# Residual MLP with layer norms and weights gathered by token group

A Trainium2 kernel in Tile, and a series of changes to it. Each change is traced through the code, then its result is given.

The kernel sorts the tokens by one of `NG` = 15 groups and works through `NW` = 16 windows of 512 tokens; the shapes give `NC` = `NJ` = `Q` = 4, `D` = 512, `NQ` = 64 and `B` = 16. A section before the windows uses the pool `prep` to build index tables, condition rows and one weight matrix per group, and computes extra rows for tiles that hold more than one group. Per window, GpSimd gathers rows of `x` and of the tables, ScalarE and VectorE normalize and transpose them, and TensorE sums the blocks X, V and H into PSUM tiles of tag `p1`. `hidden`, `layer2`, `last_a` and `last_b` finish the window, and `put_out` scatters it to `out`. Tile orders accesses to the same tile and hands out the slots of each tag, while `tc.manual_schedule()` leaves each engine's instructions in the order in which the code writes them.

## The inputs

The reference program's inputs, by name, type and shape:

~~~text
x: float32 [16, 512, 512]
itok_BxS_0_999: int32 [16, 512]
itok_BxS_0_4: int32 [16, 512]
cond_512: float32 [16, 256]
cond_64: float32 [16, 64]
fside_Bx32_0: float32 [16, 32]
mask_BxS_ik0: int32 [16, 512]
L0_cond_pw_g: float32 [500, 512]
L0_cond_pw_b: float32 [500, 512]
L0_cond_cp_g: float32 [5, 512]
L0_cond_cp_b: float32 [5, 512]
L0_cond_tm_g: float32 [5, 512]
L0_cond_tm_b: float32 [5, 512]
L0_cond_ms_g: float32 [3, 512]
L0_cond_ms_b: float32 [3, 512]
L0_cond_mem_W1: float32 [256, 512]
L0_cond_mem_b1: float32 [512]
L0_cond_mem_W2: float32 [512, 512]
L0_cond_mem_b2: float32 [512]
L0_cond_mem_g: float32 [512]
L0_cond_mem_be: float32 [512]
L0_cond_noi_W1: float32 [64, 512]
L0_cond_noi_b1: float32 [512]
L0_cond_noi_W2: float32 [512, 512]
L0_cond_noi_b2: float32 [512]
L0_cond_noi_g: float32 [512]
L0_cond_noi_be: float32 [512]
L0_cond_res_W1: float32 [32, 512]
L0_cond_res_b1: float32 [512]
L0_cond_res_W2: float32 [512, 512]
L0_cond_res_b2: float32 [512]
L0_cond_res_g: float32 [512]
L0_cond_res_be: float32 [512]
L0_cond_int_W1: float32 [3072, 512]
L0_cond_int_b1: float32 [512]
L0_cond_int_W2: float32 [512, 512]
L0_cond_int_b2: float32 [512]
L0_cond_int_g: float32 [512]
L0_cond_int_be: float32 [512]
L0_cond_aw: float32 [6]
~~~

## The kernel

This version passes the check below.

~~~python
from contextlib import ExitStack
import concourse.bass as bass
import concourse.tile as tile
from concourse import mybir
from concourse.masks import make_identity
from concourse._compat import with_exitstack
F32 = mybir.dt.float32
I32 = mybir.dt.int32
AF = mybir.ActivationFunctionType
ALU = mybir.AluOpType
AX = mybir.AxisListType
P = 128
EPS = 1e-5
@with_exitstack
def kernel_body(ctx: ExitStack, tc: tile.TileContext, a: dict, out: bass.AP):
    nc = tc.nc
    B, S, D = a["x"].shape
    NT = B * S
    NJ = S // P
    NC = D // P
    NW = NT // S
    Q = 4
    L = P // Q
    NR5 = a["tm_bT"].shape[1]
    NR3 = a["ms_g"].shape[0]
    NR = NR5 + NR3
    NG = NR5 * NR3
    NB1 = NG * B
    x_rows = a["x"].rearrange("b s d -> (b s) d")
    out_rows = out.rearrange("b s d -> (b s) d")
    const = ctx.enter_context(tc.tile_pool(name="const", bufs=1))
    catp = ctx.enter_context(tc.tile_pool(name="catp", bufs=1))
    gp = ctx.enter_context(tc.tile_pool(name="gp", bufs=3))
    xnp = ctx.enter_context(tc.tile_pool(name="xnp", bufs=2))
    small = ctx.enter_context(tc.tile_pool(name="small", bufs=4))
    ps_1 = ctx.enter_context(tc.tile_pool(name="ps_1", bufs=4, space=bass.MemoryType.PSUM))
    ps_2 = ctx.enter_context(tc.tile_pool(name="ps_2", bufs=4, space=bass.MemoryType.PSUM))
    dram = ctx.enter_context(tc.tile_pool(name="dram", bufs=1, space=bass.MemoryType.DRAM))
    pair_w = dram.tile([NG * P, NC * D], F32, name="pair_w")
    cp_rows = dram.tile([NR5, D], F32, name="cp_rows")
    nc.sync.dma_start(cp_rows[:, :], a["ct"][:, :D])
    rows_1 = dram.tile([NB1, D], F32, name="rows_1")
    rows_2 = dram.tile([NB1 + (NG - 1) * P, D], F32, name="rows_2")
    wx_ = const.tile([P, NC, D], F32, name="wx_")
    wh_ = const.tile([P, NC, D], F32, name="wh_")
    w2 = const.tile([P, NC, D], F32, name="w2")
    vs = [const.tile([P, NC, D], F32, name=f"vs{k}") for k in range(3)]
    xbs = [const.tile([P, NJ, D], F32, name=f"xbs{k}") for k in range(3)]
    rows = const.tile([P, 3, D], F32, name="rows")
    ident = const.tile([P, P], F32, name="ident")
    make_identity(nc, ident)
    mhalf = const.tile([P, NJ], F32, name="mhalf")
    nc.gpsimd.memset(mhalf, -0.5)
    tok = const.tile([P, NJ, NW], I32, name="tok")
    i_pw = const.tile([P, NJ, NW], I32, name="i_pw")
    i_cp = const.tile([P, NJ, NW], I32, name="i_cp")
    prim = const.tile([P, NJ, NW], F32, name="prim")
    i_add = const.tile([P, Q, NW], I32, name="i_add")
    i_w = const.tile([P, Q, NW], I32, name="i_w")
    def gather(dst, table, idx, **kw):
        nc.gpsimd.indirect_dma_start(dst, None, table, bass.IndirectOffsetOnAxis(ap=idx, axis=0), **kw)
    def stats(mv, k, src, p, tag):
        st = small.tile([P, 6], F32, tag="st", name="st" + tag, bufs=8)
        nc.vector.bn_stats(st[:p], src)
        nc.vector.bn_aggr(mv[:p, k, :], st[:p])
    def inv_std(mv, n, p, tag):
        ve = small.tile([P, n], F32, tag="ve" + tag, name="ve" + tag)
        nc.vector.tensor_scalar_add(ve[:p], mv[:p, :, 1], EPS)
        rs = small.tile([P, n], F32, tag="rs" + tag, name="rs" + tag)
        nc.gpsimd.tensor_tensor(rs[:p], ve[:p], mhalf[:p, :n], ALU.pow)
        return rs
    def neg_mean(mv, rs, n, tag):
        nm = small.tile([P, n], F32, tag="nm" + tag, name="nm" + tag)
        nc.vector.scalar_tensor_tensor(nm, mv[:, :, 0], -1.0, rs, ALU.mult, ALU.mult)
        return nm
    def rot_tile(blk, name):
        return catp.tile([P, Q, NC, NJ, L], F32, tag=f"rot{blk}", name=name)
    def turn(rot, j, src):
        nc.vector.transpose(rot[:, :, :, j, :].rearrange("p q c t -> p c q t"),
                            src.rearrange("p (c q t) -> p c q t", c=NC, q=Q))
    def spread(rot, blk, name, queues=(nc.sync,)):
        cat = catp.tile([P, Q, NC, P], F32, tag=f"cat{blk}", name=name)
        for q in range(Q):
            for g in range(Q):
                queues[(q * Q + g) % len(queues)].dma_start(cat[q * L : (q + 1) * L, g].rearrange("p c t -> p (c t)"),
                                  rot[g * L : (g + 1) * L, q].rearrange("p c j t -> p (c j t)"))
        return cat
    def gather_x(st):
        w = st["w"]
        st["xb"] = xb = xbs[(w + 2) % 3]
        for j in range(NJ):
            gather(xb[:, j, :], x_rows, tok[:, j, w : w + 1])
    def gather_h(st, j):
        w = st["w"]
        pw = gp.tile([P, 2 * D], F32, tag="pw", name=f"pw{w}_{j}")
        gather(pw, a["pw"], i_pw[:, j, w : w + 1])
        cp = gp.tile([P, D], F32, tag="cp", name=f"cp{w}_{j}")
        gather(cp, cp_rows[:, :], i_cp[:, j, w : w + 1])
        st["g", j] = pw, cp
    mats = {}
    def gather_w(t):
        w, g = divmod(t, Q)
        mats[t] = v = v03 if t == 3 else vs[t % 3]
        gather(v.rearrange("p c f -> p (c f)"), pair_w[:, :], i_w[:, g, w : w + 1],
               bounds_check=NG * P - 1, oob_is_err=False)
    def gather_add(st, g):
        w = st["w"]
        st["add", g] = t = gp.tile([P, D], F32, tag="add", name=f"add{w}_{g}", bufs=4)
        gather(t, rows_2[:, :], i_add[:, g, w : w + 1])
    def x_stats(st):
        w = st["w"]
        mv = small.tile([P, NJ, 2], F32, tag="mvx", name="mvx", bufs=2)
        for j in range(NJ):
            stats(mv, j, st["xb"][:, j, :], P, "x")
        st["rs"] = inv_std(mv, NJ, P, "x")
        st["nm"] = neg_mean(mv, st["rs"], NJ, "x")
        for k in ("rs", "nm"):
            st["m" + k] = m = small.tile([P, NJ], F32, tag="m" + k, name="m" + k)
            nc.vector.tensor_mul(m, st[k], prim[:, :, w])
    def norm(st, j, rs, nm, tag):
        t = xnp.tile([P, D], F32, tag=tag, name=f"{tag}{st['w']}_{j}")
        nc.scalar.activation(t, st["xb"][:, j, :], AF.Identity, bias=st[nm][:, j : j + 1],
                             scale=st[rs][:, j : j + 1])
        return t
    def turn_x(st, j):
        if j == 0:
            st["rX"] = rot_tile("X", f"rX{st['w']}")
        turn(st["rX"], j, st["xb"][:, j, :])
    def turn_v(st, j):
        if j == 0:
            st["rV"] = rot_tile("V", f"rV{st['w']}")
        turn(st["rV"], j, norm(st, j, "mrs", "mnm", "xm"))
    def front_a(st, j):
        pw, _ = st["g", j]
        xn = norm(st, j, "rs", "nm", "xn")
        nc.vector.tensor_mul(pw[:, :D], xn, pw[:, :D])
        nc.vector.tensor_add(pw[:, :D], pw[:, :D], pw[:, D:])
        mv = small.tile([P, 1, 2], F32, tag="mvh", name="mvh")
        stats(mv, 0, pw[:, :D], P, "h")
        st["hs", j] = mv, inv_std(mv, 1, P, "h")
    def front_b(st, j):
        if j == 0:
            st["rH"] = rot_tile("H", f"rH{st['w']}")
        pw, cp = st.pop(("g", j))
        mv, rs = st.pop(("hs", j))
        nm = neg_mean(mv, rs, 1, "h")
        nc.scalar.activation(pw[:, :D], pw[:, :D], AF.Identity, bias=nm, scale=rs)
        nc.vector.tensor_mul(pw[:, :D], pw[:, :D], cp)
        turn(st["rH"], j, pw[:, :D])
    def shift_x(st, j):
        nc.gpsimd.tensor_add(st["xb"][:, j, :], st["xb"][:, j, :], rows[:, 2, :])
    def layer1(st, blk, g):
        if blk == "X":
            st["p1", g] = ps_1.tile([P, D], F32, tag="p1", name=f"p1_{st['w']}_{g}")
        wt = {"X": wx_, "V": mats.get(st["w"] * Q + g), "H": wh_}[blk]
        for c in range(NC):
            nc.tensor.matmul(st["p1", g], st["c" + blk][:, g, c, :], wt[:, c, :],
                             start=(blk == "X" and c == 0), stop=(blk == "H" and c == NC - 1))
    def hidden(st, g):
        t = st["add", g]
        nc.vector.tensor_add(t, st["p1", g], t)
        nc.scalar.activation(t, t, AF.Silu)
    def turn_z(st, g):
        if g == 0:
            st["rZ"] = rot_tile("Z", f"rZ{st['w']}")
        turn(st["rZ"], g, st["add", g])
    def layer2(st, j):
        st["p2", j] = p2 = ps_2.tile([P, D], F32, tag="p2", name=f"p2_{st['w']}_{j}")
        for c in range(NC):
            nc.tensor.matmul(p2, st["cZ"][:, j, c, :], w2[:, c, :], start=(c == 0), stop=(c == NC - 1))
    def last_a(st, j):
        if j == 0:
            st["mvy"] = small.tile([P, NJ, 2], F32, tag="mvy", name="mvy", bufs=2)
            st["y"] = yp.tile([P, NJ, D], F32, tag="y", name=f"y{st['w']}")
        y = st["y"][:, j, :]
        nc.vector.tensor_add(y, st["p2", j], rows[:, 0, :])
        stats(st["mvy"], j, y, P, "y")
    def last_b(st, j):
        if j == 0:
            st["rsy"] = inv_std(st["mvy"], NJ, P, "y")
        y = st["y"][:, j, :]
        nc.vector.scalar_tensor_tensor(y, y, st["mvy"][:, j, 0:1], rows[:, 1, :], ALU.subtract, ALU.mult)
        nc.vector.scalar_tensor_tensor(y, y, st["rsy"][:, j : j + 1], st["xb"][:, j, :], ALU.mult, ALU.add)
    def put_out(st, j):
        w = st["w"]
        nc.gpsimd.indirect_dma_start(out_rows, bass.IndirectOffsetOnAxis(ap=tok[:, j, w : w + 1], axis=0),
                                     st["y"][:, j, :], None)
    yp = ctx.enter_context(tc.tile_pool(name="yp", bufs=1))
    ctx.enter_context(tc.manual_schedule())
    prep_stack = ExitStack()
    prep = prep_stack.enter_context(tc.tile_pool(name="prep", bufs=1))
    NQ = B * NJ
    PW = (a["pw"].shape[0] - 1).bit_length()
    def flat_cat(blk, name):
        return catp.tile([P, Q, NC, P], F32, tag=f"cat{blk}", name=name).rearrange("p g c t -> p g (c t)")
    def flat_rot(blk, name):
        return rot_tile(blk, name).rearrange("p q c j t -> p q (c j t)")
    def w1_block(k):
        return a["int_W1"][k * D : (k + 1) * D].rearrange("(c p) n -> p c n", p=P)
    idx = prep.tile([P, 3, NQ], I32, name="idx")
    for k, nm in enumerate(("idx_c", "idx_m", "idx_pw")):
        nc.sync.dma_start(idx[:, k, :], a[nm])
    aw = prep.tile([P, 6], F32, name="aw")
    nc.scalar.dma_start(aw, a["aw"].partition_broadcast(P))
    tg = gp.tile([P, D], F32, tag="cp", name="tg")[:NR]
    nc.scalar.dma_start(tg[:NR5], a["ct"][:, D:])
    nc.scalar.dma_start(tg[NR5:], a["ms_g"])
    ws = yp.tile([P, NC, D], F32, tag="y", name="ws")
    nc.sync.dma_start(ws, w1_block(5))
    wt = v03 = flat_cat("Z", "wt")
    nc.sync.dma_start(wt, w1_block(1))
    stT, w1s = [], []
    at = 0
    for nm in ("mem", "noi", "res"):
        k = a[nm + "T"].shape[0]
        kk = min(k, P)
        n = k // kk
        t = prep.tile([kk, n, B], F32, name="stT" + nm)
        nc.scalar.dma_start(t, a[nm + "T"].rearrange("(c p) b -> p c b", p=kk))
        stT.append(t)
        t = xbs[2][:kk, at : at + n, :]
        at += n
        nc.scalar.dma_start(t, a[nm + "_W1"].rearrange("(c p) f -> p c f", p=kk))
        w1s.append(t)
    b1c = prep.tile([P, 4, NC], F32, name="b1c")
    nc.scalar.dma_start(b1c, a["b1c"])
    vr = gp.tile([P, D], F32, tag="cp", name="vr")[:9]
    nc.scalar.dma_start(vr, a["vecs"][:9])
    rb2 = xnp.tile([P, D], F32, tag="xm", name="rb2")
    for s in range(3):
        nc.scalar.dma_start(rb2[s * L : (s + 1) * L], a["vecs"][3 * s].partition_broadcast(L))
    w2s = [flat_rot("H", "w2smem"), flat_cat("H", "w2snoi"), w2]
    for t, nm in zip(w2s, ("mem", "noi", "res")):
        nc.sync.dma_start(t, a[nm + "_W2"].rearrange("(c p) f -> p c f", p=P))
    tabs = prep.tile([P, 3, NC, L], F32, name="tabs")
    nc.vector.memset(tabs, 0.0)
    for k, (nm, lo, hi) in enumerate((("tm_bT", 0, NR5), ("ms_bT", NR5, NR), ("cp_bT", 0, NR5))):
        nc.sync.dma_start(tabs[:, k, :, lo:hi], a[nm].rearrange("(c p) r -> p c r", p=P))
    w1x = [flat_cat("V", "w1x0"), flat_rot("V", "w1x1"), xbs[1]]
    for s in range(3):
        nc.sync.dma_start(w1x[s], w1_block(2 + s))
    nc.sync.dma_start(wh_, w1_block(0))
    nc.sync.dma_start(rows, a["vecs"][9:12].partition_broadcast(P))
    def iota(name, shape, pattern, base=0, step=0):
        t = prep.tile([P] + shape, F32, name=name)
        nc.gpsimd.iota(t, pattern, base=base, channel_multiplier=step, allow_small_or_imprecise_dtypes=True)
        return t
    i_col = iota("i_col", [P], [[1, P]])
    i_row = iota("i_row", [1], [[0, 1]], step=1)
    i_grp = iota("i_grp", [NG], [[1, NG]])
    i_two = iota("i_two", [2, NQ], [[0, 2], [1, NQ]])
    vals = prep.tile([P, 2, NQ], F32, name="vals")
    nc.gpsimd.iota(vals[:, 0].rearrange("p (b j) -> p b j", b=B), [[S, B], [1, NJ]], base=0,
                   channel_multiplier=NJ, allow_small_or_imprecise_dtypes=True)
    h1 = prep.tile([P, NC, 3, L], F32, name="h1")
    nc.gpsimd.memset(h1, 0.0)
    inq = prep.tile([P, 1], F32, name="inq")
    for q in range(Q):
        nc.gpsimd.iota(inq[q * L : (q + 1) * L], [[0, 1]], base=0, channel_multiplier=1,
                       allow_small_or_imprecise_dtypes=True)
    cc = prep.tile([P, NB1], F32, name="cc")
    i_batch = [[0, NR3], [0, NR5], [1, B]]
    i_c = [[0, NR3], [1, NR5], [0, B]]
    i_m = [[1, NR3], [0, NR5], [0, B]]
    def fill_cc(pattern, base):
        nc.gpsimd.iota(cc.rearrange("p (m c b) -> p m c b", m=NR3, c=NR5), pattern, base=base,
                       channel_multiplier=0, allow_small_or_imprecise_dtypes=True)
    fill_cc(i_batch, 0)
    tri = prep.tile([P, P], F32, name="tri")
    nc.vector.tensor_scalar(tri, i_col, i_row, None, ALU.is_gt)
    ones = prep.tile([P, P], F32, name="ones")
    nc.vector.memset(ones, 1.0)
    first = prep.tile([P, P], F32, name="first")
    nc.vector.tensor_scalar(first, ones, i_row, 0.0, ALU.mult, ALU.is_equal)
    n_x = prep.tile([P, Q, Q], F32, name="n_x")
    nc.vector.memset(n_x, 0.0)
    there = prep.tile([P, Q, NW], F32, name="there")
    nc.vector.memset(there, 0.0)
    upto = prep.tile([P, NG + 1], F32, name="upto")
    nc.vector.memset(upto[:, :1], 0.0)
    mx = prep.tile([P, 1], F32, name="mx")
    nc.vector.tensor_reduce(mx, aw, AX.X, ALU.max)
    nmx = prep.tile([P, 1], F32, name="nmx")
    nc.vector.tensor_scalar_mul(nmx, mx, -1.0)
    ex = prep.tile([P, 6], F32, name="ex")
    nc.scalar.activation(ex, aw, AF.Exp, bias=nmx)
    cmp_ = prep.tile([P, 3, NQ], F32, name="cmp_")
    nc.vector.tensor_copy(cmp_, idx)
    grp = prep.tile([P, 1, NQ], F32, name="grp")
    nc.vector.scalar_tensor_tensor(grp[:, 0, :], cmp_[:, 1, :], float(NR5), cmp_[:, 0, :], ALU.mult, ALU.add)
    of_grp, run, tmp = [t.rearrange("p c f -> p (c f)")[:, : NG * NQ] for t in vs]
    def by_grp(t):
        return t.rearrange("p (g q) -> p g q", g=NG)
    nc.vector.tensor_tensor(by_grp(of_grp), grp.to_broadcast([P, NG, NQ]),
                            i_grp.unsqueeze(2).to_broadcast([P, NG, NQ]), ALU.is_equal)
    nc.vector.tensor_tensor_scan(run, of_grp, of_grp, 0.0, ALU.add, ALU.max)
    nc.vector.tensor_copy(upto[:, 1:], by_grp(run)[:, :, NQ - 1])
    cnt = prep.tile([P, NG], F32, name="cnt")
    nc.vector.tensor_sub(cnt, upto[:, 1:], upto[:, :NG])
    pc = ps_2.tile([P, 2, NG], F32, tag="p2", name="pc")
    nc.tensor.matmul(pc[:, 0, :], tri, cnt, start=True, stop=True)
    nc.tensor.matmul(pc[:, 1, :], ones, cnt, start=True, stop=True)
    nc.vector.scalar_tensor_tensor(vals[:, 1], grp[:, 0], float(1 << PW), cmp_[:, 2], ALU.mult, ALU.add)
    sm = prep.tile([P, 1], F32, name="sm")
    nc.vector.tensor_reduce(sm, ex, AX.X, ALU.add)
    rsm = prep.tile([P, 1], F32, name="rsm")
    nc.vector.reciprocal(rsm, sm)
    wx = prep.tile([P, 6], F32, name="wx")
    nc.vector.tensor_scalar_mul(wx, ex, rsm)
    tot = prep.tile([P, NG], F32, name="tot")
    nc.vector.tensor_copy(tot, pc[:, 1, :])
    ends = prep.tile([P, NG], F32, name="ends")
    nc.vector.tensor_tensor_scan(ends, tot, tot, 0.0, ALU.add, ALU.max)
    begs = prep.tile([P, NG], F32, name="begs")
    nc.vector.tensor_sub(begs, ends, tot)
    base = prep.tile([P, NG], F32, name="base")
    nc.vector.tensor_sub(base, pc[:, 0, :], upto[:, :NG])
    nc.vector.scalar_tensor_tensor(base, base, -1.0, begs, ALU.add, ALU.add)
    nc.vector.tensor_tensor(by_grp(tmp), by_grp(run), base.unsqueeze(2).to_broadcast([P, NG, NQ]), ALU.add)
    nc.vector.tensor_mul(tmp, tmp, of_grp)
    pos = prep.tile([P, NQ], F32, name="pos")
    nc.vector.tensor_reduce(pos, tmp.rearrange("p (g q) -> p q g", g=NG), AX.X, ALU.add)
    def row_col(pos, n, tag):
        pi = prep.tile([P, n], I32, name="pi" + tag)
        nc.vector.tensor_copy(pi, pos)
        t = prep.tile([P, 3, n], I32, name="rc" + tag)
        nc.vector.tensor_scalar(t[:, 0], pi, P - 1, None, ALU.bitwise_and)
        sh = (P * Q).bit_length() - 1
        up = NW.bit_length() - 1
        lo = P.bit_length() - 1
        nc.vector.tensor_scalar(t[:, 1], pi, lo - up, (Q - 1) << up, ALU.logical_shift_right, ALU.bitwise_and)
        nc.vector.tensor_scalar(t[:, 2], pi, sh, None, ALU.logical_shift_right)
        f = prep.tile([P, 3, n], F32, name="rf" + tag)
        nc.vector.tensor_copy(f, t)
        nc.vector.tensor_add(f[:, 1], f[:, 1], f[:, 2])
        return f[:, 0], f[:, 1]
    prow, pcol = row_col(pos, NQ, "t")
    pg = ps_1.tile([P, NC, NR], F32, tag="p1", name="pg")
    for c in range(NC):
        nc.tensor.transpose(pg[:, c], tg[:, c * P : (c + 1) * P], ident[:NR, :NR])
    pv = ps_1.tile([P, NC, 3, 3], F32, tag="p1", name="pv")
    for c in range(NC):
        nc.tensor.transpose(pv[:, c].rearrange("p s v -> p (s v)"), vr[:, c * P : (c + 1) * P], ident[:9, :9])
    for s in range(3):
        n = stT[s].shape[1]
        ph = ps_2.tile([P, NC, B], F32, tag="p2", name=f"ph{s}")
        for c in range(NC):
            for k in range(n):
                nc.tensor.matmul(ph[:, c, :], w1s[s][:, k, c * P : (c + 1) * P], stT[s][:, k, :],
                                 start=(k == 0), stop=(k == n - 1))
        for c in range(NC):
            nc.scalar.activation(h1[:, c, s, :B], ph[:, c, :], AF.Silu, bias=b1c[:, s, c : c + 1])
    pn = ps_2.tile([P, 2, NQ], F32, tag="p2", name="pn")
    U = 4
    for q0 in range(0, NQ, U):
        oh = gp.tile([P, U, 2, P], F32, tag="pw", name=f"oh{q0}")
        for u in range(U):
            q = q0 + u
            nc.vector.tensor_scalar(oh[:, u, 0], i_col, prow[:, q : q + 1], None, ALU.is_equal)
            nc.vector.scalar_tensor_tensor(oh[:, u, 1].rearrange("p (v q) -> p v q", v=2), i_two, pcol[:, q : q + 1],
                                           vals[:, :, q : q + 1].to_broadcast([P, 2, NQ]), ALU.is_equal, ALU.mult)
            nc.tensor.matmul(pn.rearrange("p v q -> p (v q)"), oh[:, u, 0], oh[:, u, 1],
                             start=(q == 0), stop=(q == NQ - 1))
        if q0 == 0:
            sc = prep.tile([P, NC, NR], F32, name="sc")
            nc.vector.tensor_scalar_mul(sc[:, :, :NR5], pg[:, :, :NR5], wx[:, 1:2])
            nc.vector.tensor_scalar_mul(sc[:, :, NR5:], pg[:, :, NR5:], wx[:, 5:6])
    at_n = prep.tile([P, 2, Q, NW], F32, name="at_n")
    nc.vector.tensor_copy(at_n.rearrange("p v g w -> p v (g w)"), pn)
    bm = flat_rot("Z", "bm")
    def pair_s(m):
        for k in range(NC):
            nc.scalar.activation(bm[:, k], ws[:, k], AF.Identity, scale=sc[:, k, NR5 + m : NR5 + m + 1])
    pair_s(0)
    nc.scalar.mul(wh_, wh_, wx[:, 0:1])
    nc.scalar.mul(wx_, w1x[0], wx[:, 2:3])
    def swap(dst, src, n):
        for g in range(Q):
            for j in range(NJ):
                nc.tensor.matmul(dst[g * L : (g + 1) * L, j], ident[:, j * L : (j + 1) * L], src[:, g],
                                 start=True, stop=True)
    pf = ps_2.tile([P, NJ, 2, NW], F32, tag="p2", name="pf")
    swap(pf, at_n.rearrange("p v g w -> p g v w"), 2 * NW)
    nc.vector.tensor_copy(tok, pf[:, :, 0, :])
    st = {"w": 0}
    gather_x(st)
    def shifted(src, n, bits, tag):
        i = prep.tile([P, n], I32, name="si" + tag)
        nc.vector.tensor_copy(i, src)
        nc.vector.tensor_scalar(i, i, bits, None, ALU.logical_shift_right)
        f = prep.tile([P, n], F32, name="sf" + tag)
        nc.vector.tensor_copy(f, i)
        return f
    g_n = shifted(at_n[:, 1].rearrange("p g w -> p (g w)"), Q * NW, PW, "n")
    p0 = ps_1.tile([P, Q + 1, NW], F32, tag="p1", name="p0")
    nc.tensor.matmul(p0[:, :Q].rearrange("p g w -> p (g w)"), first, g_n, start=True, stop=True)
    for g in range(Q):
        nc.tensor.matmul(p0[g * L : (g + 1) * L, Q], first[:, :L], g_n[:, g * NW : (g + 1) * NW],
                         start=True, stop=True)
    bpos = prep.tile([P, NG], F32, name="bpos")
    nc.vector.tensor_scalar_min(bpos, begs, float(NT - 1))
    _, bcol = row_col(bpos, NG, "b")
    e_of = of_grp.rearrange("p (g q) -> p g q", g=NG)
    nc.vector.tensor_tensor(e_of, i_col[:, :NQ].unsqueeze(1).to_broadcast([P, NG, NQ]),
                            bcol.unsqueeze(2).to_broadcast([P, NG, NQ]), ALU.is_equal)
    nc.vector.tensor_mul(e_of, e_of, at_n[:, 0].rearrange("p g w -> p (g w)").unsqueeze(1)
                         .to_broadcast([P, NG, NQ]))
    nc.vector.tensor_reduce(n_x.rearrange("p e g -> p (e g)")[:, :NG], e_of, AX.X, ALU.add)
    px = ps_2.tile([P, NJ, Q], F32, tag="p2", name="px")
    swap(px, n_x.rearrange("p e g -> p g e"), Q)
    tok_x = prep.tile([P, NJ, Q], I32, name="tok_x")
    nc.vector.tensor_copy(tok_x, px)
    ext = [{"w": f"e{e}", "xb": xbs[e % 2]} for e in range(Q)]
    def extra_x(e):
        for j in range(NJ):
            gather(ext[e]["xb"][:, j, :], x_rows, tok_x[:, j, e : e + 1])
    extra_x(0)
    pwg = prep.tile([P, NJ, NW], I32, name="pwg")
    nc.vector.tensor_copy(pwg, pf[:, :, 1, :])
    nc.vector.tensor_scalar(i_pw, pwg, (1 << PW) - 1, None, ALU.bitwise_and)
    nc.vector.tensor_scalar(pwg, pwg, PW, None, ALU.logical_shift_right)
    g_f = prep.tile([P, NJ, NW], F32, name="g_f")
    nc.vector.tensor_copy(g_f, pwg)
    m_f = prep.tile([P, NJ, NW], F32, name="m_f")
    nc.vector.tensor_scalar(m_f, g_f, float(NR5), None, ALU.is_ge)
    for k in range(2, NR3):
        nc.vector.scalar_tensor_tensor(m_f, g_f, float(k * NR5), m_f, ALU.is_ge, ALU.add)
    nc.vector.scalar_tensor_tensor(i_cp, m_f, -float(NR5), g_f, ALU.mult, ALU.add)
    g0 = prep.tile([P, Q, NW], F32, name="g0")
    nc.vector.tensor_copy(g0, p0[:, :Q])
    nc.vector.tensor_tensor(prim, g_f, p0[:, Q].unsqueeze(1).to_broadcast([P, NJ, NW]), ALU.is_equal)
    gather_h(st, 0)
    sel = prep.tile([P, L], F32, name="sel")
    nc.vector.tensor_add(sel, ident[:, :L], ident[:, L : 2 * L])
    nc.vector.tensor_add(sel, sel, ident[:, 2 * L : 3 * L])
    nc.vector.tensor_add(sel, sel, ident[:, 3 * L :])
    nc.vector.tensor_scalar_mul(tabs[:, 0], tabs[:, 0], wx[:, 1:2])
    nc.vector.tensor_scalar_mul(tabs[:, 1], tabs[:, 1], wx[:, 5:6])
    hs = ps_1.tile([P, D], F32, tag="p1", name="hs")
    for s in range(3):
        po = ps_1.tile([P, D], F32, tag="p1", name=f"po{s}")
        for c in range(NC):
            nc.tensor.matmul(po[c * L : (c + 1) * L], h1[:, c, s, :], w2s[s][:, c, :], start=True, stop=True)
        ev = xnp.tile([P, D], F32, tag="xn", name=f"ev{s}")
        nc.scalar.copy(ev, po)
        nc.tensor.matmul(hs[s * L : (s + 1) * L], sel, ev, start=True, stop=True)
    nc.sync.dma_start(w2, a["int_W2"].rearrange("(c p) f -> p c f", p=P))
    pbt = ps_2.tile([P, D], F32, tag="p2", name="pbt")
    for k, m in enumerate((wt, ws, wh_)):
        for c in range(NC):
            nc.tensor.matmul(pbt[c * L : (c + 1) * L], tabs[:, k, c, :], m[:, c, :],
                             start=(k == 0), stop=(k == 2))
    br2 = xnp.tile([P, D], F32, tag="xn", name="br2")
    nc.scalar.copy(br2, pbt)
    nc.vector.scalar_tensor_tensor(wx_, w1x[1], wx[:, 3:4], wx_, ALU.mult, ALU.add)
    nc.vector.scalar_tensor_tensor(wx_, w1x[2], wx[:, 4:5], wx_, ALU.mult, ALU.add)
    NS = 3 * L
    hr = rb2[:NS]
    nc.vector.tensor_add(hr, hs[:NS], rb2[:NS])
    mv = small.tile([P, 1, 2], F32, tag="mvc", name="mvc")
    stats(mv, 0, hr, NS, "c")
    rs = inv_std(mv, 1, NS, "c")
    gb = prep.tile([P, NC, 3, 3], F32, name="gb")
    for s in range(3):
        nc.vector.tensor_scalar_mul(gb[:, :, s], pv[:, :, s], wx[:, 2 + s : 3 + s])
    nc.vector.tensor_scalar(hr, hr, mv[:NS, 0, 0:1], rs[:NS], ALU.subtract, ALU.mult)
    pt = ps_1.tile([P, NC, 3, L], F32, tag="p1", name="pt")
    for c in range(NC):
        nc.tensor.transpose(pt[:, c].rearrange("p s b -> p (s b)"), hr[:, c * P : (c + 1) * P], ident[:NS, :NS])
    hTc = h1
    for j in range(NJ):
        turn_x(st, j)
    st["cX"] = spread(st["rX"], "X", "cX0", (nc.sync, nc.scalar))
    nc.vector.tensor_mul(hTc, pt, gb[:, :, :, 1:2].to_broadcast([P, NC, 3, L]))
    nc.vector.tensor_add(hTc, hTc, gb[:, :, :, 2:3].to_broadcast([P, NC, 3, L]))
    pb = ps_2.tile([P, D], F32, tag="p2", name="pb")
    for s in range(3):
        for c in range(NC):
            nc.tensor.matmul(pb[c * L : (c + 1) * L], hTc[:, c, s, :], w1x[s][:, c, :],
                             start=(s == 0), stop=(s == 2))
    br = xnp.tile([P, D], F32, tag="xn", name="br")
    nc.scalar.copy(br, pb)
    pick = gp.tile([P, D], F32, tag="add", name="pick", bufs=4)[:, : 2 * NB1].rearrange("p (v n) -> p v n", v=2)
    nc.vector.tensor_scalar(pick[:, 0], cc, inq, None, ALU.is_equal)
    fill_cc(i_c, 0)
    nc.vector.tensor_scalar(pick[:, 1], cc, inq, None, ALU.is_equal)
    fill_cc(i_m, NR5)
    nc.vector.scalar_tensor_tensor(pick[:, 1], cc, inq, pick[:, 1], ALU.is_equal, ALU.add)
    HB = NB1 // 2
    b1r = gp.tile([P, D], F32, tag="add", name="b1r", bufs=4)[:, : NC * HB].rearrange("p (c n) -> p c n", c=NC)
    nc.vector.tensor_copy(b1r, b1c[:, 3, :].unsqueeze(2).to_broadcast([P, NC, HB]))
    for h in range(2):
        pr = ps_2.tile([P, D], F32, tag="p2", name=f"pr{h}")[:HB]
        nc.tensor.matmul(pr, pick[:, 1, h * HB : (h + 1) * HB], br2, start=True, stop=False)
        for c in range(NC):
            nc.tensor.matmul(pr[:, c * P : (c + 1) * P], b1r[:, c, :], ident, start=False, stop=False)
        nc.tensor.matmul(pr, pick[:, 0, h * HB : (h + 1) * HB], br, start=False, stop=True)
        t = gp.tile([P, D], F32, tag="add", name=f"rows{h}", bufs=4)[:HB]
        nc.scalar.copy(t, pr)
        nc.sync.dma_start(rows_1[h * HB : (h + 1) * HB, :], t)
        nc.sync.dma_start(rows_2[h * HB : (h + 1) * HB, :], t)
    def pair(k):
        m, c = divmod(k, NR5)
        if c == 0 and m > 0:
            pair_s(m)
        v = vs[k % 3]
        for i in range(NC):
            nc.vector.scalar_tensor_tensor(v[:, i], wt[:, i], sc[:, i, c : c + 1], bm[:, i], ALU.mult, ALU.add)
        nc.sync.dma_start(pair_w[k * P : (k + 1) * P, :], v.rearrange("p c f -> p (c f)"))
    def extra(k):
        pe = ps_2.tile([P, D], F32, tag="p2", name=f"pe{k}")
        for c in range(NC):
            nc.tensor.matmul(pe, ext[k // Q]["cV"][:, k % Q, c, :], vs[k % 3][:, c, :],
                             start=(c == 0), stop=(c == NC - 1))
        t = gp.tile([P, D], F32, tag="add", name=f"adde{k}", bufs=4)
        gather(t, rows_1[:, :], i_addx[:, k : k + 1])
        return k, pe, t
    def extra_end(x):
        k, pe, t = x
        nc.vector.tensor_add(t, pe, t)
        nc.sync.dma_start(rows_2[NB1 + (k - 1) * P : NB1 + k * P, :], t)
    def act_stats(s, tag):
        xb = s["xb"]
        sums = small.tile([P, 2, NJ], F32, tag="sums", name="sums" + tag)
        junk = xnp.tile([P, D], F32, tag="xn", name="junk" + tag)
        for j in range(NJ):
            nc.scalar.activation(junk, xb[:, j, :], AF.Identity, accum_out=sums[:, 0, j : j + 1])
        nmean = small.tile([P, NJ], F32, tag="nmean", name="nmean" + tag)
        nc.scalar.mul(nmean, sums[:, 0], -1.0 / D)
        for j in range(NJ):
            nc.scalar.activation(junk, xb[:, j, :], AF.Square, bias=nmean[:, j : j + 1],
                                 accum_out=sums[:, 1, j : j + 1])
        ve = small.tile([P, NJ], F32, tag="vea", name="vea" + tag)
        nc.vector.tensor_scalar(ve, sums[:, 1], 1.0 / D, EPS, ALU.mult, ALU.add)
        s["rs"] = small.tile([P, NJ], F32, tag="rsx", name="rsa" + tag)
        nc.gpsimd.tensor_tensor(s["rs"], ve, mhalf, ALU.pow)
        s["nm"] = small.tile([P, NJ], F32, tag="nmx", name="nma" + tag)
        nc.vector.tensor_mul(s["nm"], nmean, s["rs"])
    def extra_turn(e):
        s = ext[e]
        s["mrs"], s["mnm"] = s["rs"], s["nm"]
        for j in range(NJ):
            turn_v(s, j)
        s["cV"] = spread(s["rV"], "V", f"cVe{e}")
    mv = small.tile([P, NJ, 2], F32, tag="mvx", name="mvx", bufs=2)
    for j in range(NJ):
        stats(mv, j, ext[0]["xb"][:, j, :], P, "x")
    ext[0]["rs"] = inv_std(mv, NJ, P, "x")
    ext[0]["nm"] = neg_mean(mv, ext[0]["rs"], NJ, "x")
    bx = shifted(n_x.rearrange("p e g -> p (e g)"), Q * Q, S.bit_length() - 1, "x")
    i_addx = prep.tile([P, Q * Q], I32, name="i_addx")
    nc.vector.scalar_tensor_tensor(i_addx[:, :NG], i_grp, float(B), bx[:, :NG], ALU.mult, ALU.add)
    extra_x(1)
    pair(1)
    extra_turn(0)
    for g in range(Q):
        layer1(st, "X", g)
    act_stats(ext[1], "1")
    pair(2)
    pair(3)
    ends_ = [extra(k) for k in (1, 2, 3)]
    extra_turn(1)
    extra_x(2)
    act_stats(ext[2], "2")
    pair(0)
    gather_h(st, 1)
    for k in (4, 5, 6, 7):
        if ends_:
            extra_end(ends_.pop(0))
        pair(k)
        ends_.append(extra(k))
    extra_end(ends_.pop(0))
    extra_turn(2)
    extra_x(3)
    act_stats(st, "0")
    for k in ("rs", "nm"):
        st["m" + k] = m = small.tile([P, NJ], F32, tag="m" + k, name="m" + k)
        nc.vector.tensor_mul(m, st[k], prim[:, :, 0])
    gather_h(st, 2)
    for k in (8, 9, 10, 11):
        extra_end(ends_.pop(0))
        pair(k)
        ends_.append(extra(k))
    act_stats(ext[3], "3")
    extra_end(ends_.pop(0))
    extra_turn(3)
    nc.vector.tensor_scalar(i_w, g0, float(P), i_row, ALU.mult, ALU.add)
    nc.vector.tensor_tensor(there[:, :3, 1:], g0[:, :3, 1:], g0[:, 1:, : NW - 1], ALU.is_equal)
    nc.vector.tensor_tensor(there[:, 3:, 1:], g0[:, 3:, 1:], g0[:, :1, 1:], ALU.is_equal)
    nc.vector.tensor_tensor(there[:, 2:3, 1:2], g0[:, 2:3, 1:2], g0[:, :1, :1], ALU.is_equal)
    nc.vector.scalar_tensor_tensor(i_w, there, float(NG * P), i_w, ALU.mult, ALU.add)
    b_n = shifted(at_n[:, 0].rearrange("p g w -> p (g w)"), Q * NW, S.bit_length() - 1, "b")
    own = prep.tile([P, Q * NW], F32, name="own")
    nc.vector.tensor_scalar(own, g_n, float(P), i_row, ALU.mult, ALU.add)
    nc.vector.tensor_scalar_add(own, own, float(NB1 - P))
    com = prep.tile([P, Q * NW], F32, name="com")
    nc.vector.scalar_tensor_tensor(com, g_n, float(B), b_n, ALU.mult, ALU.add)
    nc.vector.tensor_sub(com, com, own)
    g0 = g0.rearrange("p g w -> p (g w)")
    nc.vector.tensor_tensor(g0, g_n, g0, ALU.is_equal)
    nc.vector.tensor_mul(com, com, g0)
    nc.vector.tensor_add(i_add.rearrange("p g w -> p (g w)"), com, own)
    for k in (12, 13, 14):
        extra_end(ends_.pop(0))
        pair(k)
        ends_.append(extra(k))
    for j in range(NJ):
        turn_v(st, j)
    st["cV"] = spread(st["rV"], "V", "cV0")
    nx = {"w": 1}
    gather_x(nx)
    for t in range(4):
        gather_w(t)
    for x in ends_:
        extra_end(x)
    for j in range(NJ):
        front_a(st, j)
        front_b(st, j)
        if j == 0:
            gather_h(st, 3)
    st["cH"] = spread(st["rH"], "H", "cH0")
    prep_stack.close()
    def first_window(st, nx):
        for g in range(NJ):
            layer1(st, "V", g)
            if g < 3:
                gather_add(st, g)
            if g < 2:
                gather_h(nx, g)
            if g > 0:
                gather_w(g + 3)
            if g == 0:
                x_stats(nx)
            elif g == 1:
                for j in range(NJ):
                    turn_x(nx, j)
                nx["cX"] = spread(nx["rX"], "X", "cX1")
            else:
                turn_v(nx, 2 * g - 4)
                turn_v(nx, 2 * g - 3)
            shift_x(st, g)
        nx["cV"] = spread(nx["rV"], "V", "cV1")
        front_a(nx, 0)
        front_b(nx, 0)
        front_a(nx, 1)
        gather_h(nx, 2)
    def end_hidden(st, older):
        hidden(st, 3)
        turn_z(st, 2)
        if older is not None:
            last_b(older, 3)
        turn_z(st, 3)
        st["cZ"] = spread(st["rZ"], "Z", f"cZ{st['w']}")
        if older is not None:
            put_out(older, 2)
            put_out(older, 3)
    def step(s, older, prev, st, nx):
        if s < 4:
            layer1(st, "X", s)
        elif s >= 12:
            layer1(st, "H", s - 12)
        elif s % 2 == 0:
            layer1(st, "V", (s - 4) // 2)
        elif prev is not None:
            layer2(prev, (s - 5) // 2)
        if s == 0 and prev is not None:
            end_hidden(prev, older)
        if s == 0 and nx is not None:
            gather_x(nx)
        if s in (6, 8, 10, 12) and prev is not None:
            last_a(prev, (s - 6) // 2)
        if s >= 13:
            hidden(st, s - 13)
            if s >= 14:
                turn_z(st, s - 14)
            if prev is not None:
                last_b(prev, s - 13)
                if s >= 14:
                    put_out(prev, s - 14)
        if s == 1:
            front_a(st, 2)
        elif s == 2:
            front_a(st, 3)
            front_b(st, 2)
        elif s == 3:
            front_b(st, 3)
        elif s == 4:
            st["cH"] = spread(st["rH"], "H", f"cH{st['w']}")
        if 5 <= s < 9:
            shift_x(st, s - 5)
        if s in (5, 7, 9, 11) and Q * st["w"] + (s + 1) // 2 < Q * NW:
            gather_w(Q * st["w"] + (s + 1) // 2)
        if 9 <= s < 13:
            gather_add(st, s - 9)
        if nx is None:
            return
        if s == 4:
            x_stats(nx)
        elif s == 5:
            for j in range(NJ):
                turn_x(nx, j)
        elif s == 6:
            nx["cX"] = spread(nx["rX"], "X", f"cX{nx['w']}")
            turn_v(nx, 0)
            turn_v(nx, 1)
            gather_h(nx, 0)
        elif s == 7:
            turn_v(nx, 2)
            turn_v(nx, 3)
            gather_h(nx, 1)
        elif s == 8:
            nx["cV"] = spread(nx["rV"], "V", f"cV{nx['w']}")
        elif s in (9, 11):
            front_a(nx, (s - 9) // 2)
            if s == 11:
                gather_h(nx, 2)
        elif s in (10, 12):
            front_b(nx, (s - 10) // 2)
        elif s == 13:
            gather_h(nx, 3)
    older = prev = None
    for w in range(NW):
        if w:
            nx = {"w": w + 1} if w + 1 < NW else None
        else:
            first_window(st, nx)
        for s in range(12 if w == 0 else 0, 16):
            step(s, older, prev, st, nx)
        older, prev, st = prev, st, nx
    end_hidden(prev, older)
    prev["y"] = yp.tile([P, NJ, D], F32, tag="y", name="y_last")
    for j in range(NJ):
        layer2(prev, j)
        y = prev["y"][:, j, :]
        nc.vector.tensor_add(y, prev["p2", j], rows[:, 0, :])
        mv = small.tile([P, 1, 2], F32, tag="mvh", name="mvl")
        stats(mv, 0, y, P, "y")
        rs = inv_std(mv, 1, P, "h")
        nc.vector.scalar_tensor_tensor(y, y, mv[:, 0, 0:1], rows[:, 1, :], ALU.subtract, ALU.mult)
        nc.vector.scalar_tensor_tensor(y, y, rs, prev["xb"][:, j, :], ALU.mult, ALU.add)
        put_out(prev, j)
def kernel(**inputs):
    import numpy as np
    import concourse.bacc as bacc
    from concourse.bass_utils import run_bass_kernel_spmd
    v = {k.removeprefix("L0_cond_"): np.asarray(t) for k, t in inputs.items()}
    B, S, D = v["x"].shape
    NJ = S // P
    def cols(t):
        return t.reshape(B, P, NJ).transpose(1, 0, 2).reshape(P, B * NJ)
    def rows(t):
        return t.reshape(B, P, NJ).transpose(0, 2, 1).reshape(B, S)
    lay = {
        "x": v["x"],
        "idx_pw": cols(v["itok_BxS_0_999"]),
        "idx_c": cols(v["itok_BxS_0_4"]),
        "idx_m": cols(v["mask_BxS_ik0"]),
        "rows_c": rows(v["itok_BxS_0_4"]),
        "rows_m": rows(v["mask_BxS_ik0"]),
        "memT": v["cond_512"].T,
        "noiT": v["cond_64"].T,
        "resT": v["fside_Bx32_0"].T,
        "pw": np.concatenate([v["pw_g"], v["pw_b"]], axis=1),
        "ct": np.concatenate([v["cp_g"], v["tm_g"]], axis=1),
        "ms_g": v["ms_g"],
        "cp_bT": v["cp_b"].T,
        "tm_bT": v["tm_b"].T,
        "ms_bT": v["ms_b"].T,
        "b1c": np.stack([v[n + "_b1"] for n in ("mem", "noi", "res", "int")])
        .reshape(4, D // P, P).transpose(2, 0, 1),
        "vecs": np.stack([v[n + k] for n in ("mem", "noi", "res", "int") for k in ("_b2", "_g", "_be")]),
        "aw": v["aw"],
    }
    for n in ("mem_W1", "mem_W2", "noi_W1", "noi_W2", "res_W1", "res_W2", "int_W1", "int_W2"):
        lay[n] = v[n]
    nc = bacc.Bacc("TRN2", target_bir_lowering=False, num_devices=1)
    arrays, aps = {}, {}
    for name, t in lay.items():
        t = np.ascontiguousarray(t)
        arrays[f"in_{name}"] = t
        aps[name] = nc.dram_tensor(f"in_{name}", t.shape, mybir.dt.from_np(t.dtype), kind="ExternalInput").ap()
    out = nc.dram_tensor("out_0", (B, S, D), F32, kind="ExternalOutput").ap()
    with tile.TileContext(nc) as tc:
        kernel_body(tc, aps, out)
    r = run_bass_kernel_spmd(nc, [arrays], core_ids=[0])
    return r.results[0]["out_0"]
~~~

## The check

Each version is built for the chip and then run in the instruction-level simulator with its race detector on. The run must end, and the outputs must be finite and agree with the reference within bounds. A version can fail by a data race (a PSUM bank conflict among them), a semaphore race, a deadlock, NaN or inf, wrong values, a read of memory that it has not written, or a refusal by the build. The simulator fills memory that was never written with NaN and refuses most reads of bytes that still belong to an earlier tile. Tile gives a tile its slot at its first write; tiles of one tag take their slots in the order in which the code first writes them, while other ready work may be reordered; a deadlock over slots is found when the kernel is built.

## Change 1, to the kernel above

~~~diff
--- before.py
+++ after.py
@@ -480,7 +480,7 @@
                              start=(s == 0), stop=(s == 2))
     br = xnp.tile([P, D], F32, tag="xn", name="br")
     nc.scalar.copy(br, pb)
-    pick = gp.tile([P, D], F32, tag="add", name="pick", bufs=4)[:, : 2 * NB1].rearrange("p (v n) -> p v n", v=2)
+    pick = prep.tile([P, 2, NB1], F32, name="pick")
     nc.vector.tensor_scalar(pick[:, 0], cc, inq, None, ALU.is_equal)
     fill_cc(i_c, 0)
     nc.vector.tensor_scalar(pick[:, 1], cc, inq, None, ALU.is_equal)
@@ -686,8 +686,8 @@
             front_b(st, 3)
         elif s == 4:
             st["cH"] = spread(st["rH"], "H", f"cH{st['w']}")
-        if 5 <= s < 9:
-            shift_x(st, s - 5)
+        if s in (3, 4, 5, 8):
+            shift_x(st, (3, 4, 5, 8).index(s))
         if s in (5, 7, 9, 11) and Q * st["w"] + (s + 1) // 2 < Q * NW:
             gather_w(Q * st["w"] + (s + 1) // 2)
         if 9 <= s < 13:
~~~

The change gives `pick` a tile of its own in `prep` instead of a slot of the tag `add`, and moves the four `shift_x` calls in `step` to steps 3, 4, 5 and 8. Two things are to be checked: whether `prep` with the added tile fits in SBUF beside the other pools, and whether each `shift_x` follows every read of the unshifted `xb` slice by `norm` and `turn_x`.

`pick` is `[P, 2, NB1]` in F32, and with `NB1` = 240 it takes 1,920 bytes per partition. `const` holds nine 8 KiB tiles, 6 KiB of `rows` and 2 KiB of small tables. `catp` has eight 8 KiB tags, `gp` has 12 + 6 + 8 KiB, `xnp` and `yp` have 8 KiB each and `small` has 2.5 KiB. That is 188.5 of the roughly 208 KiB that the Trainium skill (SBUF — State Buffer) calls usable, so 19.5 KiB remain. The other `prep` tiles sum to 16.2 KiB; with `pick` the pool takes 18.1 KiB and fits.

`turn_x`, `turn_v` and `front_a` for slices 0 and 1 read a window's `xb` during the window before, or in `first_window` for window 1. `front_a(st, 2)` and `front_a(st, 3)` stand at steps 1 and 2 of its own window. The first `shift_x` stands at step 3, so each slice is shifted once, behind all these reads. Window 0 enters `step` at 12 and is shifted in `first_window`. `last_b` reads from step 13 of the next window on.

Verdict: it passes the check.

Result: the version passed the check.

## Change 2, to the kernel above

~~~diff
--- before.py
+++ after.py
@@ -467,7 +467,7 @@
     pt = ps_1.tile([P, NC, 3, L], F32, tag="p1", name="pt")
     for c in range(NC):
         nc.tensor.transpose(pt[:, c].rearrange("p s b -> p (s b)"), hr[:, c * P : (c + 1) * P], ident[:NS, :NS])
-    hTc = h1
+    hTc = prep.tile([P, NC, 3, L], F32, name="hTc")
     for j in range(NJ):
         turn_x(st, j)
     st["cX"] = spread(st["rX"], "X", "cX0", (nc.sync, nc.scalar))
~~~

The change gives `hTc` a tile of its own in `prep`, where it was before another name for `h1`. Two things are to be checked: whether every element of `hTc` that the `pb` matmuls read is written first by the `tensor_mul` from `pt`, and whether `prep` with the added tile fits in SBUF beside the other pools.

Each of the four transposes into `pt[:, c]` turns 96 rows and 128 columns of `hr` into 128 partitions and 96 columns, which is the whole `[3, L]` block of that `c`. `nc.vector.tensor_mul(hTc, pt, ...)` then writes all of `hTc`, 4 × 3 × 32 = 384 columns on 128 partitions, and the `tensor_add` below it updates the same columns in place. The `pb` matmuls read `hTc[:, c, s, :]` for four `c` and three `s`, the same 384 columns. Tile orders them behind the two VectorE writes, so the new tile is never read unwritten. No later line reads `h1`.

The new tile takes 384 × 4 = 1,536 bytes per partition. The other pools take 80 (`const`), 64 (`catp`), 26 (`gp`), 8 (`xnp`), 8 (`yp`) and 2.5 KiB (`small`), together 188.5 KiB. The Trainium skill (SBUF — State Buffer) gives about 208 KiB usable, which leaves 19.5 KiB. `prep` grows from 16.2 to 17.7 KiB and fits.

Verdict: it passes the check.

Result: the version passed the check.

## Change 3, on top of change 1

~~~diff
--- before.py
+++ after.py
@@ -467,7 +467,7 @@
     pt = ps_1.tile([P, NC, 3, L], F32, tag="p1", name="pt")
     for c in range(NC):
         nc.tensor.transpose(pt[:, c].rearrange("p s b -> p (s b)"), hr[:, c * P : (c + 1) * P], ident[:NS, :NS])
-    hTc = h1
+    hTc = prep.tile([P, NC, 3, L], F32, name="hTc")
     for j in range(NJ):
         turn_x(st, j)
     st["cX"] = spread(st["rX"], "X", "cX0", (nc.sync, nc.scalar))
@@ -480,7 +480,7 @@
                              start=(s == 0), stop=(s == 2))
     br = xnp.tile([P, D], F32, tag="xn", name="br")
     nc.scalar.copy(br, pb)
-    pick = prep.tile([P, 2, NB1], F32, name="pick")
+    pick = gp.tile([P, D], F32, tag="add", name="pick", bufs=4)[:, : 2 * NB1].rearrange("p (v n) -> p v n", v=2)
     nc.vector.tensor_scalar(pick[:, 0], cc, inq, None, ALU.is_equal)
     fill_cc(i_c, 0)
     nc.vector.tensor_scalar(pick[:, 1], cc, inq, None, ALU.is_equal)
~~~

The change gives `hTc` a tile of its own in `prep` in place of `h1`, and puts `pick` back into a slot of the tag `add` in `gp`. Two things are to be checked: whether `pick` is last read before a later `add` tile needs its slot, and whether `hTc` is written in full before the `pb` matmuls read it.

The first tiles of tag `add` are written in the order `pick`, `b1r`, the two `t` of the loop over `h`, and then the `t` of `extra(1)`. The tag has four slots, so the first four tiles each get one and the fifth is the first that needs a released slot. `pick` is last read by `nc.tensor.matmul(pr, pick[:, 0, h * HB : (h + 1) * HB], br, start=False, stop=True)` with `h` = 1. The inputs of the matmuls into `pr`, which are `pick`, `b1r`, `br2`, `br` and `ident`, are all written above them, and none of these matmuls waits for anything that `extra` produces. The slot is therefore released before `extra(1)` must have it. The 480 columns that `pick` uses fit in the 512 of the tile.

The four transposes fill `pt` with 4 × 96 = 384 columns, and `tensor_mul` writes all 384 columns of `hTc` from it. The `tensor_add` and the `pb` matmuls follow as tracked readers of the same tile and touch no other column. In `prep`, 1,536 bytes of `hTc` replace 1,920 bytes of `pick`, so the pool is smaller than in the version it starts from.

Verdict: it passes the check.

Result: the version passed the check.

## Change 4, on top of change 3

~~~diff
--- before.py
+++ after.py
@@ -467,7 +467,7 @@
     pt = ps_1.tile([P, NC, 3, L], F32, tag="p1", name="pt")
     for c in range(NC):
         nc.tensor.transpose(pt[:, c].rearrange("p s b -> p (s b)"), hr[:, c * P : (c + 1) * P], ident[:NS, :NS])
-    hTc = prep.tile([P, NC, 3, L], F32, name="hTc")
+    hTc = h1
     for j in range(NJ):
         turn_x(st, j)
     st["cX"] = spread(st["rX"], "X", "cX0", (nc.sync, nc.scalar))
@@ -584,7 +584,10 @@
     act_stats(ext[3], "3")
     extra_end(ends_.pop(0))
     extra_turn(3)
-    nc.vector.tensor_scalar(i_w, g0, float(P), i_row, ALU.mult, ALU.add)
+    nc.vector.tensor_scalar(i_w.rearrange("p g w -> p (g w)"), p0[:, :Q].rearrange("p g w -> p (g w)"),
+                            float(P), i_row, ALU.mult, ALU.add)
+    g0 = prep.tile([P, Q, NW], F32, name="g0")
+    nc.vector.tensor_copy(g0, p0[:, :Q])
     nc.vector.tensor_tensor(there[:, :3, 1:], g0[:, :3, 1:], g0[:, 1:, : NW - 1], ALU.is_equal)
     nc.vector.tensor_tensor(there[:, 3:, 1:], g0[:, 3:, 1:], g0[:, :1, 1:], ALU.is_equal)
     nc.vector.tensor_tensor(there[:, 2:3, 1:2], g0[:, 2:3, 1:2], g0[:, :1, :1], ALU.is_equal)
~~~

The change makes `hTc` name `h1` again, computes `i_w` straight from `p0`, and fills a second `prep` tile named `g0` from `p0` at that later place. Two things are to be checked: whether the second `g0` can take its slot once the first is released, and whether the four slots of tag `p1` suffice while `p0` stays live until these reads.

The first `g0` is written by `nc.vector.tensor_copy(g0, p0[:, :Q])`, and no line reads it before the name is bound again. That copy is its only access, so its slot is free once the copy is done, and the second `g0` of the same 256 bytes can take it.

`p0` holds one of the four `p1` slots and is now last read by the second copy, below `extra_turn(3)`. Far above that place, `layer1(st, "X", g)` first writes one `p1` tile for each of four `g`, and each stays live until `hidden` at step 13 or later. Three of them fill the tag, and the first matmul of `g` = 3 waits for the slot of `p0`.

`tc.manual_schedule()` keeps each engine's written order. On TensorE the matmuls of `extra(1)` stand behind the waiting one. On VectorE `extra_end` needs their `pe`, and it stands ahead of the late reads of `p0`. Those reads thus wait for `pe`, `pe` waits for `g` = 3, and `g` = 3 waits for the slot that the reads keep occupied. The circle is closed.

Verdict: it deadlocks.

Result: the version deadlocked.

~~~text
DeadlockException: Deadlock detected!
Tile p1_0_3_833 (needed by I-834, InstMatmult from kernel.py::157) is waiting for a slot of tag 'p1' of pool 'ps_1' (bufs=4); all of that tag's slots are held by p0_536, p1_0_0_818, p1_0_1_823, p1_0_2_828.
Tile cVe1_906 (needed by I-907, InstDMACopy from kernel.py::85) is waiting for a slot of tag 'catV' of pool 'catp' (bufs=1); all of that tag's slots are held by cVe0_801.
Tile adde5_998 (needed by I-1001, InstDMACopy from kernel.py::61) is waiting for a slot of tag 'add' of pool 'gp' (bufs=4); all of that tag's slots are held by adde1_871, adde2_880, adde3_889, adde4_978.
If the tiles on a line above must be live at the same time, raise bufs= for their tag or give some of them another tag.
  line 786, in kernel: with tile.TileContext(nc) as tc:
~~~
